# A change to a kernel

A Trainium2 kernel in raw Bass. Each change is traced through the code before it is run; then its result is given, and at the end why.

## The inputs

From the reference program:

~~~python
kernel_name = 'mk_dlrm_tower_d1_rec_r8_b3b4ac'
~~~

The reference program's inputs, by name, type and shape:

~~~text
dense_ctx: float32 [512, 16]
ids: int32 [512, 40]
tbl_0: float32 [1000, 32]
tbl_1: float32 [125000, 32]
tbl_2: float32 [1250, 32]
tbl_3: float32 [1000, 32]
tbl_4: float32 [12500, 32]
tbl_5: float32 [1000, 32]
tbl_6: float32 [125000, 32]
tbl_7: float32 [12500, 32]
tbl_8: float32 [1250, 32]
tbl_9: float32 [125000, 32]
tbl_10: float32 [1250, 32]
tbl_11: float32 [1250, 32]
tbl_12: float32 [1250, 32]
tbl_13: float32 [1000, 32]
tbl_14: float32 [1000, 32]
tbl_15: float32 [12500, 32]
tbl_16: float32 [1250, 32]
tbl_17: float32 [1250, 32]
tbl_18: float32 [1250, 32]
tbl_19: float32 [1250, 32]
tbl_20: float32 [1250, 32]
tbl_21: float32 [12500, 32]
tbl_22: float32 [1250, 32]
tbl_23: float32 [12500, 32]
tbl_24: float32 [1250, 32]
tbl_25: float32 [1000, 32]
tbl_26: float32 [1250, 32]
tbl_27: float32 [1000, 32]
tbl_28: float32 [12500, 32]
tbl_29: float32 [1250, 32]
tbl_30: float32 [125000, 32]
tbl_31: float32 [125000, 32]
tbl_32: float32 [12500, 32]
tbl_33: float32 [1250, 32]
tbl_34: float32 [1250, 32]
tbl_35: float32 [1000, 32]
tbl_36: float32 [1250, 32]
tbl_37: float32 [1000, 32]
tbl_38: float32 [12500, 32]
tbl_39: float32 [1250, 32]
W_top1: float32 [32, 512]
b_top1: float32 [512]
W_top2: float32 [512, 256]
b_top2: float32 [256]
W_top3: float32 [256, 1]
L0_rec_W: float32 [780, 32, 32]
L0_rec_dense_w: float32 [780, 16]
L0_rec_dense_b: float32 [16]
L0_rec_gamma: float32 [16]
L0_rec_beta: float32 [16]
~~~

## The kernel

This version passes the check below.

~~~python
import numpy as np
import concourse.bass as bass
from concourse import mybir
from contextlib import ExitStack
B, F, E, D = 512, 40, 32, 16
CTX = 16
N1, N2 = 512, 256
LN_EPS = 0.001
P = 128
BT = B // P
R = P // E
G = F // R
ROWS_OF = [sum(range(1, j + 1)) for j in range(G)]
NBR = G * (G + 1) // 2
HALVES = 2
BH = B // HALVES
TH = BH // P
CR = 4
NC = -(-NBR // CR)
RAW = 4
PRODS = 3
LAG = 2
RING = 6
XT = 4
HIGH_BITS = 0xFFFFF000
def build(nc, ids, tables, w_nat, w_dense, dense_b, gamma, beta, ctx_in, w1, b1, w2, b2, w3,
          ident_in, sel_in, out):
    fp32, f32r, i32, u32 = mybir.dt.float32, mybir.dt.float32r, mybir.dt.int32, mybir.dt.uint32
    ALU, ACT, AX = mybir.AluOpType, mybir.ActivationFunctionType, mybir.AxisListType
    with ExitStack() as ctx:
        def sb(name, shape, dt=fp32):
            return ctx.enter_context(nc.sbuf_tensor(name, shape, dt))
        def psum(name, shape, dt=fp32):
            return ctx.enter_context(nc.psum_tensor(name, shape, dt))
        def sem(name):
            return ctx.enter_context(nc.semaphore(name))
        w_stack = sb("w_stack", [P, R, NBR, P], f32r)
        x_stack = sb("x_stack", [P, G, R, BH], f32r)
        xT = sb("xT", [P, XT, BH])
        emb = sb("emb", [P, RING, TH, R, E])
        emb_high = sb("emb_high", [P, TH, R, E])
        emb_parts = sb("emb_parts", [P, TH, R, 2, E], f32r)
        wd_sb = sb("wd_sb", [P, NBR * R, D])
        prod = sb("prod", [P, PRODS, R, BH])
        ids_sb = sb("ids_sb", [P, F, BT], i32)
        ident_r = sb("ident_r", [P, P], f32r)
        spread = sb("spread", [P, 4 * R + 2, E], f32r)
        ident_raw = emb_high[:].rearrange("p t r e -> p (t r e)")[:, 0:P]
        ident = ident_r[:].bitcast(fp32)
        early = sb("early", [P, (RAW + 2) * CR * P])
        w_raw = early[:, 0:RAW * CR * P].rearrange("p (u c) -> p u c", u=RAW)
        w_high = early[:, RAW * CR * P:].rearrange("p (u c) -> p u c", u=2)
        w_parts = x_stack[:, G - 2:G].rearrange("p j q b -> p (j q b)").rearrange("p (s u c) -> p s u c", s=2, u=2)
        w_high_r, w_low_r = w_parts[:, 0], w_parts[:, 1]
        w2_sb = early[:, 0:N1 // P * N2].rearrange("p (k n) -> p k n", n=N2)
        a1_first = early[:, N1 // P * N2:N1 // P * (N2 + BH)].rearrange("p (k b) -> p k b", b=BH)
        a2 = early[:, N1 // P * (N2 + BH):N1 // P * (N2 + BH) + N2 // P * BH].rearrange("p (k b) -> p k b", b=BH)
        a1 = [a1_first, prod[:, 0]]
        y_sb = prod[0:1, 1, 0:HALVES, :]
        hT = early[:, 5 * CR * P:5 * CR * P + BH]
        catT = early[0:D + CTX, 5 * CR * P + BH:5 * CR * P + 2 * BH]
        w1_sb = sb("w1_sb", [D + CTX, N1])
        sel = sb("sel", [P, D])
        db_sb = sb("db_sb", [P, 1])
        gcol = sb("gcol", [D + CTX, 1])
        bcol = sb("bcol", [D + CTX, 1])
        b1_sb = sb("b1_sb", [P, N1 // P])
        b2_sb = sb("b2_sb", [P, N2 // P])
        w3_sb = sb("w3_sb", [P, N2 // P])
        h_sb = sb("h_sb", [P, TH, D])
        sq = sb("sq", [P, TH, D])
        var = sb("var", [P, TH])
        std = sb("std", [P, TH])
        rstd = sb("rstd", [P, TH])
        eps = sb("eps", [P, 1])
        cat = sb("cat", [P, BT, D + CTX])
        t_ps = [psum(f"t_ps{i}", [P, R, BH]) for i in range(2)]
        hT_ps = psum("hT_ps", [P, HALVES, BH])
        x_ps = [psum(f"x_ps{i}", [P, 2, BH]) for i in range(2)]
        top_ps = psum("top_ps", [P, BH])
        ids_in = sem("ids_in")
        gathered = [sem(f"gathered{g}") for g in range(HALVES * G)]
        w_in = [sem(f"w_in{i}") for i in range(RAW)]
        w_high_ready = sem("w_high_ready")
        w_split = sem("w_split")
        w_high_kept = sem("w_high_kept")
        w_spread = sem("w_spread")
        w_kept = {e: sem(f"w_kept_{e}") for e in ("act", "dve")}
        ident_kept = sem("ident_kept")
        ident_in_sb = sem("ident_in_sb")
        consts_in = sem("consts_in")
        top_in = sem("top_in")
        memset_done = sem("memset_done")
        high_ready = sem("high_ready")
        x_split = sem("x_split")
        high_kept = sem("high_kept")
        turned = sem("turned")
        xT_kept = sem("xT_kept")
        spread_x = sem("spread_x")
        x_kept = sem("x_kept")
        t_ready = sem("t_ready")
        prod_ready = sem("prod_ready")
        summed = sem("summed")
        h_copied = sem("h_copied")
        centred_ready = sem("centred_ready")
        ln = sem("ln")
        var_ready = sem("var_ready")
        std_ready = sem("std_ready")
        cat_ready = sem("cat_ready")
        cat_turned = sem("cat_turned")
        catT_ready = sem("catT_ready")
        l1_ready = sem("l1_ready")
        a1_ready = sem("a1_ready")
        l2_ready = sem("l2_ready")
        a2_ready = sem("a2_ready")
        y_ready = sem("y_ready")
        y_kept = sem("y_kept")
        stored = sem("stored")
        block = ctx.enter_context(nc.Block())
        NG = HALVES * G
        NS = HALVES * NBR
        ORDER = [(half, J, I) for half in range(HALVES) for J in range(G) for I in range(J + 1)]
        FIRST = [ORDER.index((g // G, g % G, 0)) for g in range(NG)]
        LAST = [ORDER.index((g // G, g % G, g % G)) for g in range(NG)]
        HALF_END = [LAST[G - 1], LAST[NG - 1]]
        AHEAD = 3
        TURN_AT, SPLIT_AT, SPREAD_AT = {}, {}, {}
        for g in range(AHEAD, NG):
            waits = g > G + 2
            TURN_AT[g] = FIRST[g] - (0 if waits else 2)
            SPLIT_AT[g] = max(LAST[g] - 5, FIRST[g]) if waits else LAST[g] - 5
            SPREAD_AT[g] = SPLIT_AT[g] + 1
        def groups_at(steps, s):
            return [g for g in range(AHEAD, NG) if s == steps[g]]
        def split_after_chunk(c):
            return [g for g in range(AHEAD) if c == 4 * (g + 1)]
        def spread_after_chunk(c):
            return [g for g in range(AHEAD) if c == min(4 * (g + 1) + 1, NC - 1)]
        KEPT = 4
        def chunk_rows(c):
            return min(CR, NBR - c * CR)
        def copier(c, q):
            return "act" if q < 2 or (q == 2 and c % 2 == 0) else "dve"
        def copied(engine, c, q):
            return sum(copier(*x) == engine for x in ((d, p) for d in range(c + 1) for p in range(R)) if x <= (c, q))
        def w_bank(q):
            return t_ps[q // 2][:, 2 * (q % 2):2 * (q % 2) + 2, :].rearrange("p a b -> p (a b)")
        def keep_spread(c, engine, copy):
            for q in range(R):
                if copier(c, q) == engine:
                    cols = chunk_rows(c) * P
                    copy(w_stack[:, q, c * CR:c * CR + chunk_rows(c), :].rearrange("p k c -> p (k c)"),
                         w_bank(q)[:, 0:cols], R * c + q + 1)
        CONSTS = 16 * R
        TOP = 16 * 10
        def blocks(I, J):
            return R if I < J else R - 1
        LN = 3
        PAUSE, EVERY = 20, 4
        L1, L2 = N1 // P, N2 // P
        NORMALISE = [("sums",), ("center",), ("variance",), ("scale",), ("turn",)]
        LAYER1 = [("layer1", c) for c in range(L1)]
        LAYER2 = [("layer2", c, k) for c in range(L2) for k in range(L1)]
        PIECES_AFTER = {HALF_END[0] + LAG + n: piece for n, piece in enumerate(NORMALISE)}
        PIECES_AFTER |= {HALF_END[0] + LAG + len(NORMALISE) + PAUSE + EVERY * c: piece for c, piece in enumerate(LAYER1)}
        def pieces_after(s):
            return [PIECES_AFTER[s]] if s in PIECES_AFTER else []
        END = ([(1, "sums")] + [(0, *p) for p in LAYER2[:1]] + [(1, "center")] + [(0, *p) for p in LAYER2[1:2]] +
               [(1, "variance")] + [(0, *p) for p in LAYER2[2:5]] + [(1, "scale"), (1, "turn")] +
               [(0, *p) for p in LAYER2[5:]] + [(1, *p) for p in LAYER1] + [(0, "layer3")] +
               [(1, *p) for p in LAYER2] + [(1, "layer3")])
        def layer1_bank(half, c):
            return top_ps[:] if half == 0 else t_ps[c // 2][:, 2 * (c % 2), :]
        def y_bank(half):
            return hT_ps[0:1, 0, :] if half == 0 else top_ps[0:1, :]
        @block.sync
        def _(sp):
            sp.dma_start(ids_sb[:], ids).then_inc(ids_in, 16)
            sp.dma_start(ident_raw, ident_in).then_inc(ident_in_sb, 16)
            for c in range(NC):
                if c >= RAW:
                    sp.wait_ge(w_split, c - RAW + 1)
                sp.dma_start(w_raw[:, c % RAW, 0:chunk_rows(c) * P],
                             w_nat[:, c * CR * P:(c * CR + chunk_rows(c)) * P]).then_inc(w_in[c % RAW], 16)
            for j in range(R):
                sp.dma_start(wd_sb[j * E:(j + 1) * E].rearrange("p k d -> p (k d)"),
                             w_dense[j:j + 1, :].to_broadcast([E, NBR * R * D])).then_inc(consts_in, 16)
            sp.wait_ge(memset_done, 1)
            sp.wait_ge(w_split, NC)
            for dst, src in ((sel[:], sel_in), (db_sb[0:D], dense_b), (gcol[0:D], gamma),
                             (bcol[0:D], beta), (w1_sb[:], w1), (b1_sb[:], b1),
                             (w2_sb, w2.rearrange("(k p) n -> p k n", p=P)), (b2_sb[:], b2),
                             (w3_sb[:], w3),
                             (cat[:, :, D:], ctx_in.rearrange("(t p) c -> p t c", p=P))):
                sp.dma_start(dst, src).then_inc(top_in, 16)
            sp.wait_ge(y_kept, HALVES)
            sp.dma_start(out, y_sb.rearrange("p h b -> p (h b)")).then_inc(stored, 16)
            sp.wait_ge(stored, 16)
        @block.gpsimd
        def _(pool):
            pool.wait_ge(ids_in, 16)
            for g in range(NG):
                half, J = divmod(g, G)
                if g >= RING:
                    pool.wait_ge(x_split, g - RING + 1)
                    pool.wait_ge(turned, g - RING + 1)
                for t in range(TH):
                    for r in range(R):
                        f = J * R + r
                        pool.indirect_dma_start(
                            emb[:, g % RING, t, r, :], None, tables[f],
                            bass.IndirectOffsetOnAxis(ap=ids_sb[:, f, half * TH + t:half * TH + t + 1], axis=0),
                        ).then_inc(gathered[g], 16)
        @block.scalar
        def _(act):
            def keep_high(g):
                act.wait_ge(high_ready, g + 1)
                if g >= 1:
                    act.wait_ge(spread_x, g)
                act.activation(emb_parts[:, :, :, 0, :], emb_high[:], ACT.Copy).then_inc(high_kept, 1)
            def keep_parts(g):
                act.wait_ge(spread_x, g + 1)
                for u in range(2):
                    for place in range(2):
                        act.activation(x_stack[place * 2 * E:(place + 1) * 2 * E, g % G, u::2, :],
                                       x_ps[0][u * 2 * E:(u + 1) * 2 * E], ACT.Copy).then_inc(x_kept, 1)
            def keep_xT(g):
                act.wait_ge(turned, g + 1)
                if g >= XT:
                    act.wait_ge(prod_ready, LAST[g - XT] + 1)
                act.activation(xT[:, g % XT, :], x_ps[1][:, 0, :], ACT.Copy).then_inc(xT_kept, 1)
            def top(half, piece, c=0, k=0):
                if piece == "variance":
                    act.wait_ge(var_ready, half + 1)
                    act.activation(std[:], var[:], ACT.Sqrt, bias=eps[:], scale=1.0 / D).then_inc(std_ready, 1)
                if piece == "turn":
                    act.wait_ge(cat_turned, half + 1)
                    if half == 0:
                        act.wait_ge(top_in, TOP)
                    act.activation(catT, top_ps[0:D + CTX, :], ACT.Identity, bias=bcol[:],
                                   scale=gcol[:]).then_inc(catT_ready, 1)
                if piece == "layer1":
                    act.wait_ge(l1_ready, L1 * half + c + 1)
                    act.activation(a1[half][:, c, :], layer1_bank(half, c), ACT.Relu, bias=b1_sb[:, c:c + 1]).then_inc(a1_ready, 1)
                if piece == "layer2" and k == L1 - 1:
                    act.wait_ge(l2_ready, L2 * half + c + 1)
                    act.activation(a2[:, c, :], x_ps[c][:, 0, :], ACT.Relu, bias=b2_sb[:, c:c + 1]).then_inc(a2_ready, 1)
                if piece == "layer3":
                    act.wait_ge(y_ready, half + 1)
                    act.activation(y_sb[:, half, :], y_bank(half), ACT.Copy).then_inc(y_kept, 1)
            act.wait_ge(memset_done, 1)
            act.activation(std[:, 0:1], eps[:], ACT.Sqrt)
            act.wait_ge(ident_in_sb, 16)
            act.activation(ident_r[:], ident_raw, ACT.Copy).then_inc(ident_kept, 1)
            for q in range(R):
                rows = slice(q * E, (q + 1) * E)
                act.activation(spread[rows, 4 * q + 2:4 * q + 4, :], ident_raw[rows, rows].unsqueeze(1).to_broadcast([E, 2, E]),
                               ACT.Copy).then_inc(ident_kept, 1)
            def keep_w_high(c):
                act.wait_ge(w_high_ready, c + 1)
                if c >= 2:
                    act.wait_ge(w_spread, R * (c - 1))
                cols = slice(0, chunk_rows(c) * P)
                act.activation(w_high_r[:, c % 2, cols], w_high[:, c % 2, cols], ACT.Copy).then_inc(w_high_kept, 1)
            def copy_w(dst, src, spread_count):
                act.wait_ge(w_spread, spread_count)
                act.activation(dst, src, ACT.Copy).then_inc(w_kept["act"], 1)
            keep_w_high(0)
            for c in range(NC):
                if c + 1 < NC:
                    keep_w_high(c + 1)
                keep_spread(c, "act", copy_w)
                for g in spread_after_chunk(c):
                    keep_xT(g)
                    keep_parts(g)
                for g in split_after_chunk(c):
                    keep_high(g)
            for s in range(NS):
                for g in groups_at(TURN_AT, s):
                    keep_xT(g)
                for g in groups_at(SPREAD_AT, s):
                    keep_parts(g)
                for g in groups_at(SPLIT_AT, s):
                    keep_high(g)
                for piece in pieces_after(s):
                    top(0, *piece)
            for half, *piece in END:
                top(half, *piece)
        @block.vector
        def _(dve):
            def split_chunk(c):
                cols = slice(0, chunk_rows(c) * P)
                dve.wait_ge(w_in[c % RAW], 16 * (c // RAW + 1))
                if c >= 2:
                    dve.wait_ge(w_high_kept, c - 1)
                    dve.wait_ge(w_split, c - 1)
                dve.tensor_scalar(w_high[:, c % 2, cols].bitcast(u32), w_raw[:, c % RAW, cols].bitcast(u32),
                                  HIGH_BITS, None, ALU.bitwise_and).then_inc(w_high_ready, 1)
                dve.wait_ge(w_high_ready, c + 1)
                if c >= 2:
                    dve.wait_ge(w_spread, R * (c - 1))
                dve.tensor_tensor(w_low_r[:, c % 2, cols], w_raw[:, c % RAW, cols], w_high[:, c % 2, cols],
                                  ALU.subtract).then_inc(w_split, 1)
            def copy_w(dst, src, spread_count):
                dve.wait_ge(w_spread, spread_count)
                dve.tensor_copy(dst, src).then_inc(w_kept["dve"], 1)
            def split_group(g):
                dve.wait_ge(gathered[g], 16 * R * TH)
                if g >= 1:
                    dve.wait_ge(high_kept, g)
                    dve.wait_ge(x_split, g)
                    dve.wait_ge(spread_x, g)
                x = emb[:, g % RING].rearrange("p t r e -> p (t r) e")
                high = emb_high[:].rearrange("p t r e -> p (t r) e")
                parts = emb_parts[:].rearrange("p t r s e -> p (t r) s e")
                dve.tensor_scalar(high.bitcast(u32), x.bitcast(u32), HIGH_BITS, None,
                                  ALU.bitwise_and).then_inc(high_ready, 1)
                dve.wait_ge(high_ready, g + 1)
                dve.tensor_tensor(parts[:, :, 1, :], x, high, ALU.subtract).then_inc(x_split, 1)
            def top(half, piece, c=0, k=0):
                if piece == "sums":
                    dve.wait_ge(summed, HALF_END[half] + 1)
                    if half == 0:
                        dve.wait_ge(top_in, TOP)
                    dve.tensor_scalar(hT, hT_ps[:, half, :], db_sb[:], None, ALU.add).then_inc(h_copied, 1)
                if piece == "variance":
                    centred = top_ps[:, 0:TH * D].rearrange("p (t d) -> p t d", d=D)
                    dve.wait_ge(centred_ready, half + 1)
                    dve.tensor_copy(h_sb[:], centred).then_inc(ln, 1)
                    dve.wait_ge(ln, LN * half + 1)
                    dve.tensor_tensor(sq[:], h_sb[:], h_sb[:], ALU.mult).then_inc(ln, 1)
                    dve.wait_ge(ln, LN * half + 2)
                    dve.tensor_reduce(var[:], sq[:], AX.X, ALU.add).then_inc(var_ready, 1)
                if piece == "scale":
                    dve.wait_ge(std_ready, half + 1)
                    dve.reciprocal(rstd[:], std[:]).then_inc(ln, 1)
                    dve.wait_ge(ln, LN * half + LN)
                    dve.tensor_tensor(cat[:, half * TH:(half + 1) * TH, 0:D], h_sb[:],
                                      rstd[:].unsqueeze(2).to_broadcast([P, TH, D]), ALU.mult).then_inc(cat_ready, 1)
            dve.memset(spread[:].bitcast(fp32), 0.0)
            dve.memset(hT_ps[:], 0.0)
            dve.memset(db_sb[:], 0.0)
            dve.memset(gcol[:], 1.0)
            dve.memset(bcol[:], 0.0)
            dve.memset(eps[:], LN_EPS).then_inc(memset_done, 1)
            split_chunk(0)
            for c in range(NC):
                if c + 1 < NC:
                    split_chunk(c + 1)
                keep_spread(c, "dve", copy_w)
                for g in split_after_chunk(c):
                    split_group(g)
            for s, (half, J, I) in enumerate(ORDER):
                g = half * G + J
                for ahead in groups_at(SPLIT_AT, s):
                    split_group(ahead)
                dve.wait_ge(t_ready, s + 1)
                if I == 0:
                    dve.wait_ge(xT_kept, g + 1)
                if s >= PRODS:
                    dve.wait_ge(summed, s - PRODS + 1)
                n = blocks(I, J)
                dve.tensor_tensor(prod[:, s % PRODS, 0:n, :], t_ps[s % 2][:, 0:n, :],
                                  xT[:, g % XT:g % XT + 1, :].to_broadcast([P, n, BH]), ALU.mult).then_inc(prod_ready, 1)
                for piece in pieces_after(s):
                    top(0, *piece)
            for half, *piece in END:
                top(half, *piece)
        @block.tensor
        def _(pe):
            def turn(g):
                pe.wait_ge(gathered[g], 16 * R * TH)
                if g >= 1:
                    pe.wait_ge(xT_kept, g)
                for t in range(TH):
                    last = pe.transpose(x_ps[1][:, 0, t * P:(t + 1) * P],
                                        emb[:, g % RING, t].rearrange("p r e -> p (r e)"), ident)
                last.then_inc(turned, 1)
            def spread_parts(g):
                pe.wait_ge(x_split, g + 1)
                pe.wait_ge(high_kept, g + 1)
                if g >= 1:
                    pe.wait_ge(x_kept, KEPT * g)
                for t in range(TH):
                    for r in range(0, R, 2):
                        last = pe.matmul(x_ps[0][:, r // 2, t * P:(t + 1) * P],
                                         emb_parts[:, t, r:r + 2].rearrange("p r s e -> p (r s e)"),
                                         ident_r[:], start=True, stop=True)
                last.then_inc(spread_x, 1)
            def sum_step(s):
                half, J, I = ORDER[s]
                row = ROWS_OF[J] + I
                pe.wait_ge(prod_ready, s + 1)
                if s == HALF_END[0] + 1:
                    pe.wait_ge(h_copied, 1)
                for q in range(blocks(I, J)):
                    last = pe.matmul(hT_ps[q * E:q * E + D, half, :], wd_sb[:, row * R + q, :], prod[:, s % PRODS, q, :],
                                     start=row == (0 if q < R - 1 else 1), stop=row == (NBR - 1 if q < R - 1 else NBR - 2))
                last.then_inc(summed, 1)
            def top(half, piece, c=0, k=0):
                if piece == "center":
                    pe.wait_ge(h_copied, half + 1)
                    for t in range(TH):
                        last = pe.matmul(top_ps[:, t * D:(t + 1) * D], hT[:, t * P:(t + 1) * P], sel[:], start=True,
                                         stop=True)
                    last.then_inc(centred_ready, 1)
                if piece == "turn":
                    pe.wait_ge(cat_ready, half + 1)
                    for t in range(TH):
                        last = pe.transpose(top_ps[0:D + CTX, t * P:(t + 1) * P], cat[:, half * TH + t, :], ident)
                    last.then_inc(cat_turned, 1)
                if piece == "layer1":
                    if c == 0:
                        pe.wait_ge(catT_ready, half + 1)
                    elif half == 0:
                        pe.wait_ge(a1_ready, c)
                    pe.matmul(layer1_bank(half, c), w1_sb[:, c * P:(c + 1) * P], catT, start=True,
                              stop=True).then_inc(l1_ready, 1)
                if piece == "layer2":
                    if c == 0:
                        pe.wait_ge(a1_ready, L1 * half + k + 1)
                    if k == 0 and half > 0:
                        pe.wait_ge(a2_ready, c + 1)
                    last = pe.matmul(x_ps[c][:, 0, :], w2_sb[:, k, c * P:(c + 1) * P], a1[half][:, k, :],
                                     start=k == 0, stop=k == L1 - 1)
                    if k == L1 - 1:
                        last.then_inc(l2_ready, 1)
                if piece == "layer3":
                    for k in range(L2):
                        pe.wait_ge(a2_ready, L2 * half + k + 1)
                        last = pe.matmul(y_bank(half), w3_sb[:, k:k + 1], a2[:, k, :], start=k == 0,
                                         stop=k == L2 - 1)
                    last.then_inc(y_ready, 1)
            pe.wait_ge(ident_kept, 1 + R)
            for c in range(NC):
                cols = slice(0, chunk_rows(c) * P)
                pe.wait_ge(w_high_kept, c + 1)
                pe.wait_ge(w_split, c + 1)
                for q in range(R):
                    if c >= 1:
                        e = copier(c - 1, q)
                        pe.wait_ge(w_kept[e], copied(e, c - 1, q))
                    pe.matmul(w_bank(q)[:, cols], spread[:, 4 * q + 2:4 * q + 6, :].rearrange("p s e -> p (s e)"),
                              w_high_r[:, c % 2, cols], start=True, stop=False)
                    pe.matmul(w_bank(q)[:, cols], spread[:, 4 * q:4 * q + 4, :].rearrange("p s e -> p (s e)"),
                              w_low_r[:, c % 2, cols], start=False, stop=True).then_inc(w_spread, 1)
                for g in spread_after_chunk(c):
                    turn(g)
                    spread_parts(g)
            for e in w_kept:
                pe.wait_ge(w_kept[e], copied(e, NC - 1, R - 1))
            for s, (half, J, I) in enumerate(ORDER):
                for g in groups_at(TURN_AT, s):
                    turn(g)
                for g in groups_at(SPREAD_AT, s):
                    spread_parts(g)
                row = ROWS_OF[J] + I
                if I == J:
                    pe.wait_ge(x_kept, KEPT * (half * G + J + 1))
                if s >= 2:
                    pe.wait_ge(prod_ready, s - 1)
                for q in range(blocks(I, J)):
                    last = pe.matmul(t_ps[s % 2][:, q, :], w_stack[:, q, row, :], x_stack[:, I, q, :],
                                     start=True, stop=True)
                last.then_inc(t_ready, 1)
                if s == LAG:
                    pe.wait_ge(consts_in, CONSTS)
                if s >= LAG:
                    sum_step(s - LAG)
                for piece in pieces_after(s):
                    top(0, *piece)
            for s in range(NS - LAG, NS):
                sum_step(s)
            for half, *piece in END:
                top(half, *piece)
def kernel(**inputs):
    import concourse.bacc as bacc
    from concourse.bass_utils import run_bass_kernel_spmd
    a = {k: np.ascontiguousarray(v) for k, v in inputs.items()}
    arrays = {}
    arrays["ids"] = np.ascontiguousarray(a["ids"].reshape(BT, P, F).transpose(1, 2, 0))
    for f in range(F):
        arrays[f"tbl_{f}"] = a[f"tbl_{f}"]
    pair = np.full((F, F), -1)
    pair[np.triu_indices(F, 1)] = np.arange(F * (F - 1) // 2)
    w_nat = np.zeros((R, E, NBR, R, E), a["L0_rec_W"].dtype)
    w_dense = np.zeros((R, NBR, R, D), a["L0_rec_dense_w"].dtype)
    for J in range(G):
        for I in range(J + 1):
            for q in range(R):
                for r in range(R):
                    p = pair[I * R + q, J * R + r]
                    if p >= 0:
                        w_nat[q, :, ROWS_OF[J] + I, r, :] = a["L0_rec_W"][p]
                        w_dense[r, ROWS_OF[J] + I, q, :] = a["L0_rec_dense_w"][p]
    arrays["w_nat"] = w_nat.reshape(P, NBR * P)
    arrays["w_dense"] = w_dense.reshape(R, NBR * R * D)
    arrays["dense_b"] = a["L0_rec_dense_b"].reshape(D, 1)
    arrays["gamma"] = a["L0_rec_gamma"].reshape(D, 1)
    arrays["beta"] = a["L0_rec_beta"].reshape(D, 1)
    arrays["ctx_in"] = a["dense_ctx"]
    arrays["w1"] = a["W_top1"]
    arrays["b1"] = np.ascontiguousarray(a["b_top1"].reshape(N1 // P, P).T)
    arrays["w2"] = a["W_top2"]
    arrays["b2"] = np.ascontiguousarray(a["b_top2"].reshape(N2 // P, P).T)
    arrays["w3"] = np.ascontiguousarray(a["W_top3"].reshape(N2 // P, P).T)
    arrays["ident_in"] = np.eye(P, dtype=np.float32)
    arrays["sel_in"] = np.concatenate([np.eye(E, D, dtype=np.float32) -
                                       np.where(np.arange(E)[:, None] < D, np.float32(1 / D), np.float32(0))] * R, axis=0)
    nc = bacc.Bacc("TRN2", target_bir_lowering=False, num_devices=1)
    ap = {n: nc.dram_tensor(n, v.shape, mybir.dt.from_np(v.dtype), kind="ExternalInput").ap() for n, v in arrays.items()}
    out = nc.dram_tensor("out", (B, 1), mybir.dt.float32, kind="ExternalOutput").ap()
    tables = [ap.pop(f"tbl_{f}") for f in range(F)]
    build(nc, tables=tables, out=out.rearrange("b o -> o b"), **ap)
    r = run_bass_kernel_spmd(nc, [arrays], core_ids=[0])
    return r.results[0]["out"]
~~~

## The check

Each version is built for the chip and then run in the instruction-level simulator with its race detector on. The run must end, and the outputs must be finite and agree with the reference within bounds. A version can fail by a data race, a semaphore race, a deadlock, NaN or inf, wrong values, a read of memory that it has not written, or a refusal by the build. The simulator fills memory that was never written with NaN and refuses most reads of bytes that still belong to an earlier tile.

## Change 1, to the kernel above

~~~diff
--- before.py
+++ after.py
@@ -156,21 +156,23 @@
         def blocks(I, J):
             return R if I < J else R - 1
         LN = 3
-        PAUSE, EVERY = 20, 4
         L1, L2 = N1 // P, N2 // P
+        PAUSE, EVERY, MID = 8, 4, L1
         NORMALISE = [("sums",), ("center",), ("variance",), ("scale",), ("turn",)]
         LAYER1 = [("layer1", c) for c in range(L1)]
         LAYER2 = [("layer2", c, k) for c in range(L2) for k in range(L1)]
+        BETWEEN, AFTER = LAYER1 + LAYER2[:MID], LAYER2[MID:]
         PIECES_AFTER = {HALF_END[0] + LAG + n: piece for n, piece in enumerate(NORMALISE)}
-        PIECES_AFTER |= {HALF_END[0] + LAG + len(NORMALISE) + PAUSE + EVERY * c: piece for c, piece in enumerate(LAYER1)}
+        PIECES_AFTER |= {HALF_END[0] + LAG + len(NORMALISE) + PAUSE + EVERY * c: piece for c, piece in enumerate(BETWEEN)}
         def pieces_after(s):
             return [PIECES_AFTER[s]] if s in PIECES_AFTER else []
-        END = ([(1, "sums")] + [(0, *p) for p in LAYER2[:1]] + [(1, "center")] + [(0, *p) for p in LAYER2[1:2]] +
-               [(1, "variance")] + [(0, *p) for p in LAYER2[2:5]] + [(1, "scale"), (1, "turn")] +
-               [(0, *p) for p in LAYER2[5:]] + [(1, *p) for p in LAYER1] + [(0, "layer3")] +
-               [(1, *p) for p in LAYER2] + [(1, "layer3")])
+        END = ([(1, "sums")] + [(0, *p) for p in AFTER[:1]] + [(1, "center")] + [(0, *p) for p in AFTER[1:2]] +
+               [(1, "variance")] + [(0, *p) for p in AFTER[2:]] + [(1, "scale"), (1, "turn")] +
+               [(0, "layer3")] + [(1, *p) for p in LAYER1 + LAYER2] + [(1, "layer3")])
         def layer1_bank(half, c):
             return top_ps[:] if half == 0 else t_ps[c // 2][:, 2 * (c % 2), :]
+        def layer2_bank(half, c):
+            return top_ps[:] if half == 0 and c == 0 else x_ps[c][:, 0, :]
         def y_bank(half):
             return hT_ps[0:1, 0, :] if half == 0 else top_ps[0:1, :]
         @block.sync
@@ -244,7 +246,7 @@
                     act.activation(a1[half][:, c, :], layer1_bank(half, c), ACT.Relu, bias=b1_sb[:, c:c + 1]).then_inc(a1_ready, 1)
                 if piece == "layer2" and k == L1 - 1:
                     act.wait_ge(l2_ready, L2 * half + c + 1)
-                    act.activation(a2[:, c, :], x_ps[c][:, 0, :], ACT.Relu, bias=b2_sb[:, c:c + 1]).then_inc(a2_ready, 1)
+                    act.activation(a2[:, c, :], layer2_bank(half, c), ACT.Relu, bias=b2_sb[:, c:c + 1]).then_inc(a2_ready, 1)
                 if piece == "layer3":
                     act.wait_ge(y_ready, half + 1)
                     act.activation(y_sb[:, half, :], y_bank(half), ACT.Copy).then_inc(y_kept, 1)
@@ -400,6 +402,8 @@
             def top(half, piece, c=0, k=0):
                 if piece == "center":
                     pe.wait_ge(h_copied, half + 1)
+                    if half > 0:
+                        pe.wait_ge(a2_ready, 1)
                     for t in range(TH):
                         last = pe.matmul(top_ps[:, t * D:(t + 1) * D], hT[:, t * P:(t + 1) * P], sel[:], start=True,
                                          stop=True)
@@ -418,10 +422,10 @@
                               stop=True).then_inc(l1_ready, 1)
                 if piece == "layer2":
                     if c == 0:
-                        pe.wait_ge(a1_ready, L1 * half + k + 1)
+                        pe.wait_ge(a1_ready, L1 * half + (k if half else L1 - 1) + 1)
                     if k == 0 and half > 0:
                         pe.wait_ge(a2_ready, c + 1)
-                    last = pe.matmul(x_ps[c][:, 0, :], w2_sb[:, k, c * P:(c + 1) * P], a1[half][:, k, :],
+                    last = pe.matmul(layer2_bank(half, c), w2_sb[:, k, c * P:(c + 1) * P], a1[half][:, k, :],
                                      start=k == 0, stop=k == L1 - 1)
                     if k == L1 - 1:
                         last.then_inc(l2_ready, 1)
~~~

### Trace

1. The diff, in order.
   - Constants: `PAUSE` goes 20 to 8, `MID = L1`, and `BETWEEN`/`AFTER` are built. `PIECES_AFTER` now places layer 1 and the first four layer 2 pieces of half 0 inside the step loop.
   - `END`: the half 0 layer 2 pieces shrink to `AFTER`, and `(0, "layer3")` moves ahead of the half 1 layer 1 pieces.
   - New `layer2_bank`: half 0, c 0 goes to `top_ps`; all else stays on `x_ps[c][:, 0, :]`.
   - ACT layer 2 reads `layer2_bank`.
   - PE "center" for half 1 gains a wait on `a2_ready` 1.
   - PE layer 2 of half 0, c 0 waits for `a1_ready` 4 at every k, and writes `layer2_bank`.

2. Schedule numbers. G=10 and NBR=55, so NS=110 and `HALF_END` = [54, 109]. The NORMALISE pieces sit at steps 56 to 60. The base is 54+2+5+8 = 69, so layer 1 c=0..3 comes at 69, 73, 77, 81 and layer 2 c=0, k=0..3 at 85, 89, 93, 97. No key collides and 97 is below 110, so no piece is lost. `AFTER` holds (1,0) to (1,3); END places (1,0), then (1,1), then `AFTER[2:]` with the last two. All eight half 0 pieces run once. `L1` is now defined before `MID` uses it.

3. Is `top_ps` shared with another tensor's bank? `t_ps` takes 4 KiB each, so two banks each; `hT_ps` takes 2 KiB; `x_ps` takes two tensors of 2 KiB; `top_ps` is 1 KiB. That is 4+1+2 full banks with `top_ps` in the remaining one, so no other group's `start=True` can clear its bits. Between steps 85 and 97 the matmuls on PE (turn, spread, `t_ps`, `sum_step`) go to other banks. The Trainium skill's PSUM page says a first matmul clears bits only in its own 2 KiB bank, so the spread-out accumulation of k=0..3 survives.

4. Does layer 2, k=0 at step 85 overwrite `top_ps` while ACT still reads layer 1, c=3 from it? `pe.wait_ge(a1_ready, L1 * half + (k if half else L1 - 1) + 1)` gives 0+3+1 = 4. The fourth `a1_ready` increment is on ACT's activation of c=3, which is that read. The bank is free, and all four `a1_first` columns are written. The same wait covers k=1..3.

5. Earlier layer 1: c=0 at 69 waits `catT_ready` 1, posted by ACT's read of `top_ps` in "turn". c=1..3 wait `a1_ready` 1..3, so each rewrite of `top_ps` follows the previous read. The moved time removes no wait.

6. Who wrote `w2_sb` before step 85? The sync queue loads it within the ten top loads. DVE in "sums" and ACT in "turn" wait for `TOP` = 160; PE waits `catT_ready` 1, posted after ACT's wait. PE inherits it. `b2_sb` is read by ACT itself after that wait.

7. The new early write of `a2[:, 0, :]` at step 97: `a2` spans columns 2048 to 2560 of `early`, formerly `w_high` slot 0. `w_raw`/`w_high` readers are DVE's splits and ACT's own copies. The DMA loads waited for `w_split` 14 (NC = 14), and ACT has waited for `TOP`. `w2_sb` is 0 to 1024, `a1_first` 1024 to 2048, `hT` 2560 to 2816, `catT` 2816 to 3072: no overlap.

8. Does half 1 "center" destroy the layer 2 sum in `top_ps` before ACT reads it? ACT reads it at step 97 after `l2_ready` 1 and posts `a2_ready` 1. Center now waits for `a2_ready` 1. ACT alone raises that semaphore, in order c=0, c=1, so value 1 means exactly that read.

9. `x_ps[1]` for half 0, c=1 has no wait of its own. Its last earlier reader is ACT's `keep_xT(19)`, posting `xT_kept` 20. DVE waits for 20 at step 100 and then posts `prod_ready` up to 110; `sum_step(109)` on PE waits for 110 before END. Ordered. `x_ps[0]`, first used by layer 2 in half 1, was last read by `keep_parts(19)`; PE waits for `x_kept` 80 at step 109.

10. Counters in END. `l2_ready`: 1 in the loop, 2 at (0,1,3), then 3 and 4; ACT waits L2*half+c+1 = 1, 2, 3, 4. Layer 3 of half 0 waits `a2_ready` 1 and 2; half 1 layer 2 waits `a2_ready` 1 for c=0 and 2 for c=1, then layer 3 waits 3 and 4. Consistent.

11. Moved layer 3 of half 0 writes `hT_ps[0:1, 0, :]`. DVE's "sums" of half 1 reads that same bank. PE center waited for `h_copied` 2, after that read, so there is neither collision nor lost sum. ACT then writes `y_sb` in `prod` slot 1, whose last reader is `sum_step(109)` (109 mod 3 = 1). `y_ready` comes from a later matmul, and the skill's TensorE page states that matmuls start and complete in program order. Half 1's overwrite of `a2` needs `l2_ready` 3, a matmul after layer 3 of half 0 read it.

12. Half 1 layer 1 now follows layer 3 on both queues. Its banks are four separate `t_ps` banks, and DVE's last reads are covered by `prod_ready` 110. `a1[1]` is `prod` slot 0, last read by `sum_step(108)`. "turn" of half 1 rewrites `top_ps` after `cat_ready` 2, which follows DVE's copy of the centred values; layer 3 of half 1 rewrites it after `catT_ready` 2.

13. Is there a cycle? In the loop, ACT at step 97 waits for PE's piece at step 97. PE up to that point needs ACT items only from steps at or before 97, all placed before the piece: for g=13, FIRST 61, spread 62, needed at 64. In END, ACT does variance(1), layer 2 (0,1,3), turn(1), layer 3(0). PE does center, the three remaining layer 2 pieces, turn, layer 3. Center needs ACT's step 97; PE turn needs DVE scale, which needs ACT variance, which needs DVE after center. ACT's `l2_ready` 2 comes before PE's turn. No cycle appears.

14. Legality: the new operands are a [128, 256] fp32 matmul output within one bank and an ACT read of PSUM, both allowed. The riskiest access is center(1) and layer 2 sharing `top_ps`; `pe.wait_ge(a2_ready, 1)` and the wait for `a1_ready` 4 close it from both sides. No fault was found, so a pass is expected.

Verdict before the run: it passes the check (chance of passing: 95 in 100).

### Result

The version passed the check.

## Why change 1 passed

A near version failed with a data race:

~~~text
PsumBankConflict: PSUM bank conflict (core 0): PE WRITE(top_ps) and the earlier Activation READ(top_ps) both use PSUM bank 7, partitions 0-31, and nothing orders them: the earlier instruction is Activation instruction #182 and engine PE is only synchronized with Activation instructions through #181.
Prior Instruction I-957 : ACT Activation wait:S[l2_ready]>=1 out=[dt.float32@early_set+2048:[[3072, 128], [1, 256]]] in=[dt.float32@top_ps_set:[[256, 128], [1, 256]], dt.float32@b2_sb_set:[[2, 128], [1, 1]], 1, 0] func=ActivationFunctionType.Relu  update:S[a2_ready]++1
[cut]
~~~

From that version to this one:

~~~diff
--- before.py
+++ after.py
@@ -158,5 +158,5 @@
         LN = 3
         L1, L2 = N1 // P, N2 // P
-        PAUSE, EVERY, MID = 16, 4, L1
+        PAUSE, EVERY, MID = 8, 4, L1
         NORMALISE = [("sums",), ("center",), ("variance",), ("scale",), ("turn",)]
         LAYER1 = [("layer1", c) for c in range(L1)]
@@ -403,4 +403,6 @@
                 if piece == "center":
                     pe.wait_ge(h_copied, half + 1)
+                    if half > 0:
+                        pe.wait_ge(a2_ready, 1)
                     for t in range(TH):
                         last = pe.matmul(top_ps[:, t * D:(t + 1) * D], hT[:, t * P:(t + 1) * P], sel[:], start=True,
~~~

The easiest place to break is `top_ps`. Half 0's layer 2 sum for c=0 now lies there, ACT reads it into `a2[:, 0, :]`, and half 1's "center" matmuls rewrite it in `END`. `h_copied` 2 is posted by DVE; in the near version it does not order that rewrite after ACT's read.

The near version's message names exactly this pair: PE's write of `top_ps` against ACT's Relu, which waits `l2_ready` >= 1 and posts `a2_ready`. With `PAUSE` 16 the base is 77, so the last layer 2 piece of c=0 falls at step 105. `SPREAD_AT[19]` is also 105, and ACT runs `keep_parts(19)` before that step's pieces. PE's last ACT wait there, `x_kept` 80 at step 109, therefore stops one instruction short, likely the message's #181 against #182.

Two edits mend it. `pe.wait_ge(a2_ready, 1)` orders the rewrite after the read directly. `PAUSE` 8 moves the read to step 97, ahead of `keep_xT(19)` at 100 and `keep_parts(19)` at 105, so `x_kept` 80 would cover it too. Neither edit alone was run.

The deciding rule comes from the message: two engines' accesses to one PSUM bank and partitions need an order. The skill's PSUM page agrees, and says such a collision raises a hardware error.

The trace in hindsight. Step 8 decided it, with step 14 naming the same access and wait. Recounted: pieces at 69 to 97, `a2` at columns 2048 to 2560 of `early`, `xT_kept` 20 needed at step 100, `x_kept` 80 at step 109. Steps 8 and 14 credit the wait alone and leave out that, at step 97, the `x_kept` 80 wait of step 9 also follows ACT's read. The pass settles, for the simulator, the cycle question of step 13 and the `hT_ps` and `prod` reuse of steps 11 and 12. No step rested on left-out lines.

To carry over. When a partial sum is moved into a PSUM bank that a later stage rewrites, find the wait by which the rewriting engine learns of the last read, and check whether an indirect wait still follows that read once the schedule constants shift.
